# A change to a kernel

A Trainium2 kernel in raw Bass. Each change is traced through the code before it is run; then its result is given, and at the end why.

## The inputs

From the reference program:

~~~python
kernel_name = 'mk_xattn_ffn_d2_seqx_r4_843b65'
~~~

The reference program's inputs, by name, type and shape:

~~~text
x: float32 [2, 512, 256]
ctx_1024: float32 [2, 1024, 256]
fside_Bx16xSxS2_0: float32 [2, 16, 512, 1024]
fside_SxS2_0: float32 [512, 1024]
mask_1x1xSxS2_bk1: bool [1, 1, 512, 1024]
mask_BxS2_bf0: bool [2, 1024]
L0_xattn_Wq: float32 [256, 256]
L0_xattn_bq: float32 [256]
L0_xattn_Wk: float32 [256, 256]
L0_xattn_bk: float32 [256]
L0_xattn_Wv: float32 [256, 256]
L0_xattn_bv: float32 [256]
L0_xattn_Wo: float32 [256, 256]
L0_xattn_bo: float32 [256]
L0_ffn_router_w: float32 [256, 8]
L0_ffn_w0_kernel: float32 [8, 256, 1368]
L0_ffn_w1_kernel: float32 [8, 256, 1368]
L0_ffn_wo_kernel: float32 [8, 1368, 256]
L1_xattn_Wq: float32 [256, 256]
L1_xattn_bq: float32 [256]
L1_xattn_Wk: float32 [256, 256]
L1_xattn_bk: float32 [256]
L1_xattn_Wv: float32 [256, 256]
L1_xattn_bv: float32 [256]
L1_xattn_Wo: float32 [256, 256]
L1_xattn_bo: float32 [256]
L1_ffn_conf_w: float32 [8, 256]
L1_ffn_conf_b: float32 [8]
L1_ffn_gate_w: float32 [8, 1024, 256]
L1_ffn_up_w: float32 [8, 1024, 256]
L1_ffn_down_w: float32 [8, 256, 1024]
L1_ffn_wealth: float32 [8]
~~~

## The kernel

This version passes the check below. Parts that the changes do not touch are left out, as marked.

~~~python
from contextlib import ExitStack, contextmanager
import concourse.bass as bass
from concourse import mybir
F32 = mybir.dt.float32
BF16 = mybir.dt.bfloat16
U8 = mybir.dt.uint8
U32 = mybir.dt.uint32
I32 = mybir.dt.int32
ALU = mybir.AluOpType
ACT = mybir.ActivationFunctionType
AX = mybir.AxisListType
P = 128
B, SQ, SK, D = 2, 512, 1024, 256
NH, DH = 16, 16
# ... lines 15 to 17 left out
QT = SQ // P
KT = SK // P
HG = 4
NG = NH // HG
# ... lines 22 to 25 left out
BIG = float(2.0 ** 100)
EPS = 1e-5
K_PARTS = (0, 1, 0, 2, 0, 1)
Q_PARTS = (0, 0, 1, 0, 2, 1)
STACK = 6 * DH
N_DMA = 12
PADROW = STACK
# ... lines 33 to 38 stand in the diff
        self.nc, self.t, self.sems = nc, t, []
    def sem(self, name):
        s = self.nc.alloc_semaphore(name=name)
        self.sems.append(s)
        return s
# ... lines 44 to 52 left out
    def sb(self, ctx, name, shape, dt):
        return ctx.enter_context(self.nc.sbuf_tensor(name, shape, dt))
    def banks(self, ctx, name, n):
        return ctx.enter_context(self.nc.psum_tensor(name, [P, n, 512], F32))
def identities(pr, pool, zero, done):
# ... lines 58 to 62 left out
    nc.gpsimd.affine_select(out=pr.ident[:], in_=pr.ident[:], compare_op=ALU.not_equal, fill=1.0,
                            base=0, pattern=[[-1, P]], channel_multiplier=1).then_inc(done, 1)
    nc.gpsimd.affine_select(out=pr.lower[:], in_=pr.lower[:], compare_op=ALU.is_gt, fill=0.0,
                            base=0, pattern=[[1, P]], channel_multiplier=-1).then_inc(done, 1)
    pool.wait_ge(done, 2)
    nc.gpsimd.tensor_copy(pr.ident_bf[:], pr.ident[:]).then_inc(done, 1)
    for p in range(3):
        blk = slice(32 * p, 32 * p + 32)
        pool.wait_ge(done, 3 + p)
        nc.gpsimd.tensor_copy(pr.ident3[blk], pr.ident[blk, blk]).then_inc(done, 1)
    pool.wait_ge(done, 6)
def passed(eng, step):
    eng.sem_inc(step, 1)
class RowPass:
    def __init__(self, pr, c, l, m, tag):
        self.pr, self.l, self.m = pr, l, m
        self.junk = pr.sb(c, f"junk{tag}", [P, 2, 512], F32)
        self.ps = pr.banks(c, f"s_ps{tag}", 2)
        self.ready, self.done = pr.sem(f"s_ready{tag}"), pr.sem(f"mx_done{tag}")
        self.step = pr.sem(f"row_step{tag}")
    def scores(self, pe, jobs):
        for u, j in jobs:
            i, b = divmod(u, B)
            h, half, qt = j // 8, j % 8 // 4, j % 4
            pe.wait_ge(self.done, u * 32 + j + 1)
            pe.matmul(self.ps[:, j % 2], stack(self.pr.Q[b], MROW, i % 2, h, slice(qt * P, (qt + 1) * P)),
                      stack(self.pr.K[b], MROW, i % 2, h, slice(half * 512, (half + 1) * 512)),
                      start=True, stop=True).then_inc(self.ready, 1)
    def maxima(self, dve, jobs):
        mx = self.m.mx
        for u, j in jobs:
            b = u % B
            h, half, qt = j // 8, j % 8 // 4, j % 4
            dve.wait_ge(self.ready, u * 32 + j + 1)
            first = -4 * BIG
            if half:
                dve.wait_ge(self.done, u * 32 + j + 1 - 4 + 2)
                first = mx[:, b, h, qt, 0:1]
            passed(dve, self.step)
            self.pr.nc.vector.tensor_tensor_reduce(out=self.junk[:, j % 2], in0=self.ps[:, j % 2],
                                                   in1=self.m.bias_rows[:, qt, half * 512:(half + 1) * 512],
                                                   scale=1.0, scalar=first, op0=ALU.add, op1=ALU.max,
                                                   accum_out=mx[:, b, h, qt, half:half + 1]).then_inc(self.done, 1)
def row_plan(before):
    after = [(u, j) for u in range(1, NU) for j in range(32)]
    plan = {(-1, 0): after[:before]}
    at = before
    for u in range(NU):
        for kt in range(KT):
            n = 32 * u + 4 * (kt + 1) + AHEAD
            if u == 0:
                n = before + -(-(32 + AHEAD - before) * (kt + 1) // KT)
            plan[u, kt] = after[at:n]
            at = max(at, n)
# ... lines 117 to 166 stand in the diff
        ctxT = pr.sb(c, "ctxT", [P, DT, B * SK], F32)
        wk = pr.sb(c, "wk", [P, 2, DT, D], F32)
        bk = pr.sb(c, "bk", [P, 2, DT], F32)
        wv = pr.sb(c, "wv", [P, DT, D], F32)
        bv = pr.sb(c, "bv", [P, D], F32)
        wq = pr.sb(c, "wq0", [P, DT, D], F32)
        bq = pr.sb(c, "bq0", [P, DT], F32)
        mrow = pr.sb(c, "mask_rows", [P, QT, SK // 4], U32)
        mcol = pr.sb(c, "mask_cols", [P, KT, SQ // 4], U32)
# ... lines 176 to 178 left out
        rest = pr.sb(c, "kq_rest", [P, 3, 512], F32)
        const = pr.sb(c, "stack_const", [4, SK], BF16)
        mv = pr.sb(c, "an0_mv", [P, NT, 2], F32)
        var, root, rstd = (pr.sb(c, f"an0_{x}", [P, NT], F32) for x in ("var", "root", "rstd"))
# ... lines 183 to 189 stand in the diff
        wq_in, wv_in, m_in, const_in = (pr.sem(x) for x in ("wq_in", "wv_in", "m_in", "const_in"))
        id_zero, id_done, const_done, wq_done = (pr.sem(x) for x in ("id_zero", "id_done", "const_done", "wq_done"))
        s_stats, s_mv, s_var, s_root = (pr.sem(f"an0_{x}") for x in ("stats", "mv_done", "var_done", "root_done"))
        s_rstd, s_y, s_tr, s_yT = (pr.sem(f"an0_{x}") for x in ("rstd_done", "y", "tr", "yT"))
        ready, hi_done, rest_done = pr.sem("kq_ready"), pr.sem("kq_hi_done"), pr.sem("kq_rest_done")
# ... lines 195 to 202 left out
        NA = 6
        NV = B * KT
        JOBS = [(0, j) for j in range(32)] + [(1, j) for j in range(AHEAD)]
        PER = 3
        def part(n, p):
            kind, l, dt, ch = cells[n]
            return (k_parts if kind == "k" else m.q_parts)[:, p, dt, ch * 512:(ch + 1) * 512]
        def bias(n):
            kind, l, dt, ch = cells[n]
            return bk[:, l, dt:dt + 1] if kind == "k" else bq[:, dt:dt + 1]
        def jobs_of(r):
            return JOBS[PER * r:PER * (r + 1)] if r < NC - NA - 1 else JOBS[PER * r:]
        with nc.Block() as block:
            @block.sync
            def _(sp):
# ... lines 218 to 228 left out
                for b in range(B):
                    sp.dma_start(pr.K[b][STACK:ROWS].rearrange("p s h k -> p (s h) k"),
                                 const[:].unsqueeze(1).broadcast_to([4, 2 * HG, SK])).then_inc(const_in, 16)
                    sp.dma_start(pr.Q[b][PADROW:PADROW + 1].rearrange("p s h q -> p (s h) q"),
                                 const[1:2, 0:SQ].unsqueeze(1).broadcast_to([1, 2 * HG, SQ])).then_inc(const_in, 16)
# ... lines 234 to 271 left out
            def _(pool):
# ... lines 273 to 275 left out
                g.tensor_scalar(bq[:], bq[:], 0.25, None, ALU.mult).then_inc(wq_done, 1)
                g.tensor_scalar(wq[:], wq[:], 0.25, None, ALU.mult).then_inc(wq_done, 1)
# ... lines 278 to 280 left out
                def low(n):
                    if n < NA:
                        pool.wait_ge(rest_done, n + 1)
                    pool.wait_ge(mid_done, n + 1)
                    g.tensor_tensor(part(n, 2), rest[:, n % 3], part(n, 1), ALU.subtract).then_inc(lo_done, 1)
                for n in range(NA):
# ... lines 287 to 289 left out
                g.iota(pr.place[:], pattern=[[1, CAP]], base=0, channel_multiplier=0,
                       allow_small_or_imprecise_dtypes=True)
                top.fill(pool)
                for b in range(B):
                    g.memset(pr.V[b][:], 1.0)
                for n in range(NA, NC):
                    pool.wait_ge(full_done, n - NA + 1)
                    pool.wait_ge(hi_done, n + 1)
                    pool.wait_ge(lo_done, n - 2)
                    g.tensor_tensor(rest[:, n % 3], full[:, n % 2], part(n, 0), ALU.subtract).then_inc(drest_done, 1)
# ... lines 300 to 306 stand in the diff
                def cell(n):
                    kind, l, dt, ch = cells[n]
                    if kind == "k":
                        pe.wait_ge(wk_in[l], 32)
# ... lines 311 to 316 left out
                    if 3 <= n < NA + 3:
                        pe.wait_ge(rest_done, n - 2)
                    elif n >= NA + 3:
                        pe.wait_ge(full_done, n - 2 - NA)
                    if n >= NA + 3:
# ... lines 322 to 325 left out
                    mm.then_inc(ready, 1)
                def turn(half):
                    for j in range(2):
                        pe.wait_ge(s_y, 4 * half + 2 * j + 2)
                        if half:
                            pe.wait_ge(s_yT, j + 1)
                        for i in range(2):
                            for k in range(DT):
                                mm = pe.transpose(v_ps[:, j, (k * 2 + i) * P:(k * 2 + i + 1) * P],
                                                  pr.y[:, 4 * half + 2 * j + i, k * P:(k + 1) * P], pr.ident[:])
                        mm.then_inc(s_tr, 1)
# ... lines 337 to 348 left out
                turn(0)
                cell(2)
                cell(3)
                turn(1)
# ... lines 353 to 359 left out
                for r in range(NC - NA):
                    cell(NA + r)
                    if r < NV // 2:
                        value(NV // 2 + r)
                    if (1, 0) in jobs_of(r):
# ... lines 365 to 372 stand in the diff
                def keys_in(l):
                    act.dma_start(wk[:, l], t[f"wkT{l}"].rearrange("(t p) n -> p t n", p=P)).then_inc(wk_in[l], 16)
                    act.dma_start(bk[:, l], t[f"bk{l}"]).then_inc(wk_in[l], 16)
                keys_in(0)
                for i in range(4):
                    cols = slice(i * 512, (i + 1) * 512)
# ... lines 379 to 381 left out
                def deviation(half):
                    act.wait_ge(s_var, half + 1)
                    h = slice(half * NT // 2, (half + 1) * NT // 2)
                    a.activation(root[:, h], var[:, h], ACT.Sqrt).then_inc(s_root, 1)
                def turned_out(j):
                    act.wait_ge(s_tr, j + 1)
                    a.activation(pr.yT[:, :, 2 * j * P:2 * (j + 1) * P],
                                 v_ps[:, j % 2].rearrange("p (k n) -> p k n", k=DT), ACT.Copy).then_inc(s_yT, 1)
                def high(n):
                    kind, l, dt, ch = cells[n]
                    act.wait_ge(ready, n + 1)
                    if kind == "q":
# ... lines 394 to 397 left out
                def whole(n):
                    if n >= NA + 2:
                        act.wait_ge(drest_done, n - NA - 1)
                    a.activation(full[:, n % 2], kq_ps[:, n % 3], ACT.Identity, bias=bias(n)).then_inc(full_done, 1)
                def middle(n):
                    if n < NA:
                        act.wait_ge(rest_done, n + 1)
                    else:
                        act.wait_ge(drest_done, n - NA + 1)
                    a.activation(part(n, 1), rest[:, n % 3], ACT.Copy).then_inc(mid_done, 1)
# ... lines 408 to 427 left out
                a.activation(m.bias_hi[:], mcol[:].bitcast(U8), ACT.Copy, scale=-BIG)
                act.wait_ge(wk_in[1], 32)
                for n in range(NA, NC):
                    high(n)
                    whole(n)
# ... lines 433 to 441 stand in the diff
                def statistics(half):
                    h = slice(half * NT // 2, (half + 1) * NT // 2)
                    dve.wait_ge(x_in[half], 16)
                    for i in range(half * NT // 2, (half + 1) * NT // 2):
                        v.bn_stats(pr.stats[:, i], pr.x[:, i]).then_inc(s_stats, 1)
                    for i in range(half * NT // 2, (half + 1) * NT // 2):
                        dve.wait_ge(s_stats, i + 1)
                        v.bn_aggr(mv[:, i], pr.stats[:, i]).then_inc(s_mv, 1)
                    dve.wait_ge(s_mv, (half + 1) * NT // 2)
                    v.tensor_scalar(var[:, h], mv[:, h, 1], EPS, None, ALU.add).then_inc(s_var, 1)
                def normalise(half):
                    h = slice(half * NT // 2, (half + 1) * NT // 2)
                    dve.wait_ge(s_root, half + 1)
                    v.reciprocal(rstd[:, h], root[:, h]).then_inc(s_rstd, 1)
                    dve.wait_ge(s_rstd, 5 * half + 1)
                    v.tensor_tensor(root[:, h], rstd[:, h], rstd[:, h], ALU.mult).then_inc(s_rstd, 1)
                    dve.wait_ge(s_rstd, 5 * half + 2)
                    v.tensor_tensor(root[:, h], root[:, h], var[:, h], ALU.mult).then_inc(s_rstd, 1)
                    dve.wait_ge(s_rstd, 5 * half + 3)
                    v.tensor_scalar(root[:, h], root[:, h], -0.5, 1.5, ALU.mult, ALU.add).then_inc(s_rstd, 1)
                    dve.wait_ge(s_rstd, 5 * half + 4)
                    v.tensor_tensor(rstd[:, h], rstd[:, h], root[:, h], ALU.mult).then_inc(s_rstd, 1)
                    dve.wait_ge(s_rstd, 5 * half + 5)
                    for i in range(half * NT // 2, (half + 1) * NT // 2):
                        v.tensor_scalar(pr.y[:, i], pr.x[:, i], mv[:, i, 0:1], rstd[:, i:i + 1],
                                        ALU.subtract, ALU.mult).then_inc(s_y, 1)
                def remainder(n):
# ... lines 469 to 471 left out
                    v.scalar_tensor_tensor(out=rest[:, n % 3], in0=kq_ps[:, n % 3], scalar=bias(n), in1=part(n, 0),
                                           op0=ALU.add, op1=ALU.subtract).then_inc(rest_done, 1)
                def value_out(n):
                    dve.wait_ge(v_ready, n + 1)
                    v.tensor_tensor(m.vals[:, n], v_ps[:, n % 2, 0:D], bv[:], ALU.add).then_inc(v_done, 1)
                v.memset(m.mx[:], 0.0).then_inc(row.done, 2)
# ... lines 478 to 498 left out
class NormSteps:
    def __init__(self, pr, c, tag):
        self.pr, self.tag = pr, tag
        self.mv = pr.sb(c, f"{tag}_mv", [P, NT, 2], F32)
        self.rstd = pr.sb(c, f"{tag}_rstd", [P, NT], F32)
        self.var = pr.sb(c, f"{tag}_var", [P, NT], F32)
        self.root = pr.sb(c, f"{tag}_root", [P, NT], F32)
        self.s_var, self.s_root = pr.sem(f"{tag}_var_done"), pr.sem(f"{tag}_root_done")
        self.s_mv, self.s_rstd = (pr.sem(f"{tag}_{x}") for x in ("mv", "rstd"))
        self.s_y, self.s_tr, self.s_yT = (pr.sem(f"{tag}_{x}") for x in ("y", "tr", "yT"))
    def vector(self, dve):
        nc, pr = self.pr.nc, self.pr
# ... lines 511 to 515 left out
        nc.vector.tensor_tensor(self.root[:], self.rstd[:], self.rstd[:], ALU.mult).then_inc(self.s_rstd, 1)
        dve.wait_ge(self.s_rstd, 2)
        nc.vector.tensor_tensor(self.root[:], self.root[:], self.var[:], ALU.mult).then_inc(self.s_rstd, 1)
        dve.wait_ge(self.s_rstd, 3)
        nc.vector.tensor_scalar(self.root[:], self.root[:], -0.5, 1.5, ALU.mult, ALU.add).then_inc(self.s_rstd, 1)
        dve.wait_ge(self.s_rstd, 4)
        nc.vector.tensor_tensor(self.rstd[:], self.rstd[:], self.root[:], ALU.mult).then_inc(self.s_rstd, 1)
        dve.wait_ge(self.s_rstd, 5)
        for i in range(NT):
            nc.vector.tensor_scalar(pr.y[:, i], pr.x[:, i], self.mv[:, i, 0:1], self.rstd[:, i:i + 1],
                                    ALU.subtract, ALU.mult).then_inc(self.s_y, 1)
    def pool(self, pool):
        pool.wait_ge(self.s_mv, NT)
        self.pr.nc.gpsimd.tensor_scalar(self.var[:], self.mv[:, :, 1], EPS, None, ALU.add).then_inc(self.s_var, 1)
    def tensor(self, pe, ps, use=None):
# ... lines 531 to 543 left out
    def scalar(self, act, ps):
        act.wait_ge(self.s_var, 1)
        self.pr.nc.scalar.activation(self.root[:], self.var[:], ACT.Sqrt).then_inc(self.s_root, 1)
        for j in range(NT // 2):
            act.wait_ge(self.s_tr, j + 1)
            self.pr.nc.scalar.activation(self.pr.yT[:, :, 2 * j * P:2 * (j + 1) * P],
                                         ps[:, j % 2].rearrange("p (k n) -> p k n", k=DT),
                                         ACT.Copy).then_inc(self.s_yT, 1)
def k_stack(pr, sp, l, i, b):
    for r in range(6):
        sp.dma_start(pr.K[b][r * DH:(r + 1) * DH, bass.ds(i % 2, 1)].rearrange("d o h k -> d (o h) k"),
                     pr.t["k_scr"][l, K_PARTS[r], bass.ds(i * (HG * DH), HG * DH), b * SK:(b + 1) * SK]
                     .rearrange("(h d) k -> d h k", h=HG)).then_inc(pr.load[l][b], 16)
def q_stack(pr, sp, l, i, b):
    for r in range(6):
        sp.dma_start(pr.Q[b][r * DH:(r + 1) * DH, bass.ds(i % 2, 1)].rearrange("d o h k -> d (o h) k"),
                     pr.t["q_scr"][l, Q_PARTS[r], bass.ds(i * (HG * DH), HG * DH), b * SQ:(b + 1) * SQ]
                     .rearrange("(h d) k -> d h k", h=HG)).then_inc(pr.load[l][b], 16)
# ... lines 562 to 566 left out
def prepare_attention(pr, m):
    nc, t = pr.nc, pr.t
    l = 1
    with pr.stage() as c:
# ... lines 571 to 586 left out
        with nc.Block() as block:
            @block.sync
            def _(sp):
# ... lines 590 to 592 left out
                sp.dma_start(m.bias_rows[:], t["amask"].rearrange("(t p) k -> p t k", p=P)).then_inc(m.rows_in, 16)
# ... lines 594 to 597 left out
                for b in range(B):
                    sp.dma_start(pr.K[b][PADROW:PADROW + 1].rearrange("p s h k -> p (s h) k"),
                                 padbf[:, b].unsqueeze(1).broadcast_to([1, 2 * HG, SK])).then_inc(m.pad_in, 16)
# ... lines 601 to 607 left out
            def _(pool):
                norm.pool(pool)
                pool.wait_ge(p_in, 16)
                nc.gpsimd.tensor_scalar(padbf[:].rearrange("p b k -> p (b k)"), padin[:].bitcast(U8), -BIG, None,
                                        ALU.mult).then_inc(s_pad, 1)
# ... lines 613 to 625 left out
            def _(act):
                def middle(n):
                    dt, ch = divmod(n, CH)
                    act.wait_ge(q_rest, n + 1)
                    nc.scalar.activation(parts[:, 1, dt, ch * 512:(ch + 1) * 512], rest[:, n % 2],
                                         ACT.Copy).then_inc(q_mid, 1)
                norm.scalar(act, tps)
                act.wait_ge(w_in, 32)
                nc.scalar.activation(bq4[:], bq[:], ACT.Copy, scale=0.25).then_inc(b4, 1)
                act.wait_ge(b4, 1)
                for n in range(NQ):
                    dt, ch = divmod(n, CH)
# ... lines 638 to 640 left out
                    nc.scalar.activation(full[:, n % 2], qps[:, n % 4], ACT.Identity, bias=bq4[:, dt:dt + 1],
                                         scale=0.25).then_inc(q_full, 1)
                    nc.scalar.activation(parts[:, 0, dt, ch * 512:(ch + 1) * 512], qps[:, n % 4], ACT.Identity,
                                         bias=bq4[:, dt:dt + 1], scale=0.25).then_inc(q_hi, 1)
# ... lines 645 to 648 left out
            def _(dve):
                def low(n):
                    dt, ch = divmod(n, CH)
                    dve.wait_ge(q_mid, n + 1)
                    nc.vector.tensor_tensor(parts[:, 2, dt, ch * 512:(ch + 1) * 512], rest[:, n % 2],
                                            parts[:, 1, dt, ch * 512:(ch + 1) * 512], ALU.subtract).then_inc(q_lo, 1)
                norm.vector(dve)
                for n in range(NQ):
                    dt, ch = divmod(n, CH)
# ... lines 658 to 661 left out
                    nc.vector.tensor_tensor(rest[:, n % 2], full[:, n % 2],
                                            parts[:, 0, dt, ch * 512:(ch + 1) * 512], ALU.subtract).then_inc(q_rest, 1)
# ... lines 664 to 666 left out
class Mem:
    pass
def attend(pr, l, m):
    nc, t = pr.nc, pr.t
    with pr.stage() as c:
# ... lines 672 to 681 stand in the diff
        evac_done, v_copied = (pr.sem(f"{x}{l}") for x in ("evac_done", "v_copied"))
        v_ready, v_read, v_sum = (pr.sem(f"{x}{l}") for x in ("v1_ready", "v1_read", "v1_sum"))
        if l == 0:
# ... lines 685 to 691 stand in the diff
                if l == 1:
                    for n in range(1, DT * B):
                        queries_out(pr, sp, l, m, *divmod(n, B))
                    sp.wait_ge(m.q_out[1], 48)
                    q_stack(pr, sp, l, 0, 1)
# ... lines 697 to 713 left out
                for u in range(2 * B, NU):
                    sp.wait_ge(st_ready, (u - 3) * 16)
                    passed(sp, sp_step)
                    stacks(*divmod(u, B))
                if l == 0:
                    sp.wait_ge(cut_done, KT)
# ... lines 720 to 723 left out
            def _(pool):
                def values(u, i, b):
# ... lines 726 to 729 left out
                    nc.gpsimd.tensor_copy(V[b][:, :, :, 0:DH],
                                          m.vals[:, b * KT:(b + 1) * KT, bass.ds(i * (HG * DH), HG * DH)]
                                          .rearrange("p k (h d) -> p k h d", h=HG)).then_inc(v_copied, 1)
                def cut_mask(kt):
# ... lines 734 to 737 left out
                    nc.gpsimd.tensor_scalar(x, x, -BIG, None, ALU.max).then_inc(cut_step, 1)
# ... lines 739 to 743 left out
                    nc.gpsimd.tensor_tensor(x, x, part[0], ALU.subtract).then_inc(cut_step, 1)
                    pool.wait_ge(cut_step, kt * 4 + 3)
                    passed(pool, pool_step)
                    nc.gpsimd.tensor_copy(part[1], x).then_inc(cut_step, 1)
                    pool.wait_ge(cut_step, kt * 4 + 4)
# ... lines 749 to 770 stand in the diff
                nc.gpsimd.tensor_tensor(pr.x[:], pr.x[:], m.bo[:].unsqueeze(1).broadcast_to([P, NT, D]),
                                        ALU.add).then_inc(x_bias, 1)
                pool.wait_ge(x_bias, 1)
            @block.tensor
            def _(pe):
                pe.sem_inc(pv_done, 2)
                def head_scores(u, kt, h):
                    i, b = divmod(u, B)
# ... lines 779 to 785 stand in the diff
                    if l == 0:
                        mm = pe.matmul(st_ps[:, h], pr.ident_bf[:], m.bias_hi[:, kt], start=False, stop=True)
                    else:
                        for j in range(4):
                            mm = pe.matmul(st_ps[32 * j:32 * j + 32, h], pr.ident3[:], m.bias3[:, j, kt],
                                           start=False, stop=True)
                    if h % 2:
                        mm.then_inc(st_ready, 1)
                def weigh(u, kt):
# ... lines 795 to 798 left out
                    for h in range(HG):
                        mm = pe.matmul(o_ps[32 * h:32 * h + 32, 0], V[u % B][:, kt, h], prob[:, kt % 2, h],
                                       start=(kt == 0), stop=(kt == KT - 1))
# ... lines 802 to 810 left out
                if l == 0:
                    pe.sem_inc(row.ready, 32 + len(plan[-1, 0]))
                    pe.wait_ge(load[1], 16 * N_DMA)
                else:
                    pe.wait_ge(m.pad_in, 16 * B)
                    pe.wait_ge(m.ctx_in, 48)
# ... lines 817 to 824 stand in the diff
                def step(u, kt):
                    jobs = plan[u, kt]
                    for v, j in jobs:
                        if j == 0:
                            pe.wait_ge(load[v % B], (v // B + 1) * (16 * N_DMA))
                    if l == 0:
                        head_scores(u, kt, 0)
                        head_bias(kt, 0)
                        head_scores(u, kt, 1)
                        head_bias(kt, 1)
                        row.scores(pe, jobs[:1])
                        head_scores(u, kt, 2)
                        head_bias(kt, 2)
                        row.scores(pe, jobs[1:2])
                        head_scores(u, kt, 3)
                        head_bias(kt, 3)
# ... lines 841 to 858 stand in the diff
                for u in range(NU):
                    for kt in range(KT):
                        step(u, kt)
                weigh(NU - 1, KT - 1)
            @block.scalar
            def _(act):
                act.sem_inc(exp_done, 2)
                act.sem_inc(evac_done, 2)
                if l == 1:
# ... lines 868 to 875 stand in the diff
                    nc.scalar.activation(m.out[:, i, b], o_ps[:, 0], ACT.Copy).then_inc(evac_done, 1)
                for u in range(NU):
                    for kt in range(KT):
                        for hp in range(2):
                            if hp == 0:
                                act.wait_ge(pv_done, u * 8 + kt + 1)
                            act.wait_ge(st_ready, u * 16 + kt * 2 + hp + 1)
                            nc.scalar.activation(prob[:, kt % 2, 2 * hp:2 * hp + 2], st_ps[:, 2 * hp:2 * hp + 2],
# ... lines 884 to 898 stand in the diff
                    for kt in range(KT):
                        row.maxima(dve, plan[u, kt])
def project(pr, c, l, m):
    nc = pr.nc
# ... lines 903 to 906 left out
    o_ps = pr.banks(c, f"o_tok_ps{l}", 3)
    t_ps = pr.banks(c, f"o_T_ps{l}", 2)
    y_ps = pr.banks(c, f"y_ps{l}", 2)
    o_ready, sum_done, rec_done, o_done = (pr.sem(f"{x}{l}") for x in ("o_ready", "sum_done", "rec_done", "o_done"))
    t_ready, t_done, y_ready, x_done = (pr.sem(f"{x}{l}") for x in ("t_ready", "t_done", "y_ready", "x_done"))
    with nc.Block() as block:
        @block.tensor
        def _(pe):
            def to_tokens(i):
                b, q = divmod(i, QT)
# ... lines 917 to 946 left out
        def _(act):
            for i in range(NT):
# ... lines 949 to 951 left out
                nc.scalar.activation(oT[:, i % 2], t_ps[:, i % 2, 0:D].rearrange("p (k n) -> p k n", k=DT),
                                     ACT.Copy).then_inc(t_done, 1)
        @block.vector
        def _(dve):
            def add(i):
                dve.wait_ge(y_ready, i + 1)
                nc.vector.tensor_tensor(pr.x[:, i], pr.x[:, i], y_ps[:, i % 2, 0:D], ALU.add).then_inc(x_done, 1)
# ... lines 959 to 963 left out
            for i in range(NT):
# ... lines 965 to 973 left out
                nc.vector.tensor_tensor(o[:, i % 2].rearrange("p (h d) -> p h d", h=NH), heads[:, :, 0:DH],
                                        rec[:, i % 2].unsqueeze(2).broadcast_to([P, NH, DH]),
                                        ALU.mult).then_inc(o_done, 1)
# ... lines 977 to 984 left out
    m.bias_rows = pr.sb(c, f"bias_rows{l}", [P, QT, SK], F32 if l else BF16)
    m.mx = pr.sb(c, f"mx{l}", [P, 2, HG, QT, 2], F32)
    m.mneg = pr.sb(c, f"mneg{l}", [P, 2, 2 * QT], F32)
    m.mrest = pr.sb(c, f"mrest{l}", [P, 2, 2 * QT], F32)
    m.mpart = pr.sb(c, f"mpart{l}", [P, 2, 2 * QT, 4], BF16)
# ... lines 990 to 1015 left out
def moe_capacity(pr):
# ... lines 1017 to 1019 left out
    with pr.stage() as c:
# ... lines 1021 to 1032 left out
        with pr.stage() as c1:
# ... lines 1034 to 1038 left out
            first, second, amount = g3("first"), g3("second"), [g3("amount0"), g3("amount1")]
            top, low, gate, where = g2("top"), g2("low"), [g2("gate0"), g2("gate1")], g2("where")
# ... lines 1041 to 1051 left out
            with nc.Block() as block:
# ... lines 1053 to 1097 left out
                def _(act):
# ... lines 1099 to 1101 left out
                    for g in range(NT):
                        act.wait_ge(d_ready, g + 1)
                        nc.scalar.activation(ein[:, :, :, g * CAP:(g + 1) * CAP],
                                             dps[:, g % 2].rearrange("p (k e c) -> p k e c", k=DT, e=E0),
                                             ACT.Copy).then_inc(d_done, 1)
                    act.wait_ge(d_done, NT)
                @block.vector
                def _(dve):
# ... lines 1110 to 1116 left out
                    order = pr.desc[:].unsqueeze(1).broadcast_to([P, NT, E0])
# ... lines 1118 to 1123 left out
                    def keep(k, one_hot, counted):
                        link(v.tensor_scalar(tmp[:], counted, float(CAP), None, ALU.is_lt))
                        link(v.tensor_tensor(one_hot[:], one_hot[:], tmp[:], ALU.mult))
                        if k == 0:
                            v.tensor_copy(where[:], top[:]).then_inc(m1k_done, 1)
# ... lines 1129 to 1137 left out
                    v.tensor_tensor(raw[:], logits, over_e(top[:]), ALU.subtract).then_inc(x_sub, 1)
# ... lines 1139 to 1144 left out
                    v.tensor_scalar(only[:], first[:], -1.0, 1.0, ALU.mult, ALU.add).then_inc(m1_done, 1)
# ... lines 1146 to 1153 left out
                    for g in range(NT + 2):
                        if g < NT:
                            for k, dst in enumerate((comb, disp)):
                                v.tensor_tensor(dst[:, g], amount[k][:, g].unsqueeze(2).broadcast_to([P, E0, CAP]),
                                                spot[k][:, g].unsqueeze(1).broadcast_to([P, E0, CAP]),
                                                ALU.mult).then_inc(prod_done, 1)
                        if 1 <= g <= NT:
                            dve.wait_ge(prod_done, 2 * g)
                            v.tensor_tensor(comb[:, g - 1], comb[:, g - 1], disp[:, g - 1], ALU.add).then_inc(comb_done, 1)
# ... lines 1163 to 1180 left out
        with nc.Block() as block:
# ... lines 1182 to 1247 left out
            def _(dve):
                nc.vector.memset(eout[:, :, :, 0:1], 0.0).then_inc(e_copied, 2)
                with dve.Fori(0, E0 // 2) as i:
                    for s in range(2):
                        e = i * 2 + s
                        for j, (h0, hn) in enumerate(HJ):
                            dve.wait_ge(gelu_done, e * NJ + j + 1)
                            nc.vector.tensor_tensor(hid[0:hn, j], act_out[0:hn, j % 4], h_ps[0:hn, j % 4, 256:512],
                                                    ALU.mult).then_inc(hid_done, 1)
# ... lines 1257 to 1259 left out
                for g in range(NT):
                    dve.wait_ge(y_ready, g + 1)
                    nc.vector.tensor_tensor(pr.x[:, g], pr.x[:, g], y_ps[:, g % 2, 0:D], ALU.add).then_inc(y_done, 1)
                    dve.wait_ge(y_done, g + 1)
                    nc.vector.bn_stats(pr.stats[:, g], pr.x[:, g])
def moe_top2(pr):
    nc, t = pr.nc, pr.t
    with pr.stage() as c:
# ... lines 1268 to 1279 left out
        with pr.stage() as c1:
# ... lines 1281 to 1290 left out
            top, low = [g2("bid0"), g2("bid1")], g2("bid_low")
# ... lines 1292 to 1315 left out
            with nc.Block() as block:
# ... lines 1317 to 1367 left out
                def _(dve):
# ... lines 1369 to 1384 left out
                    v.tensor_tensor(bids[:], rps[:, 0, 0:NT * E1].rearrange("p (g e) -> p g e", g=NT), by_e(cb[:]),
                                    ALU.add).then_inc(z_done, 1)
# ... lines 1387 to 1394 left out
                    v.tensor_tensor(chosen[:], one[:, 0], one[:, 1], ALU.add).then_inc(c_done, 1)
                    v.tensor_tensor(low[:], top[1][:], top[0][:], ALU.subtract).then_inc(diff_done, 1)
# ... lines 1397 to 1404 left out
                    for i, step in enumerate((1, 2, 4)):
                        dst = run[i % 2]
                        v.tensor_copy(dst[:, 0:step], src[:, 0:step]).then_inc(run_done, 1)
                        v.tensor_tensor(dst[:, step:], src[:, step:], src[:, 0:NT - step], ALU.add).then_inc(run_done, 1)
# ... lines 1409 to 1419 left out
                    for i, step in enumerate((1, 2, 4)):
                        end = ends[i]
                        v.tensor_copy(end[:, 0:step], src[:, 0:step]).then_inc(run_done, 1)
                        v.tensor_tensor(end[:, step:], src[:, step:], src[:, 0:E1 - step], ALU.add).then_inc(run_done, 1)
# ... lines 1424 to 1436 left out
                    for k in range(2):
# ... lines 1438 to 1440 left out
                        for o, x in enumerate((high, low_t)):
                            v.tensor_tensor(hot_token[:, mine, o], hot_step[:, mine],
                                            x[:].unsqueeze(2).broadcast_to([P, NT, TILES]), ALU.mult).then_inc(hot_done, 1)
                        v.tensor_scalar(hot_token[:, mine, 2], hot_step[:, mine], float(k + 1), None,
                                        ALU.mult).then_inc(hot_done, 1)
# ... lines 1446 to 1477 left out
        def results_back(eng, k, half):
            eng.dma_start(back[:, k, half * HT:(half + 1) * HT],
                          t["row_scr"][(k + 1) * TOK + half * HT * P:(k + 1) * TOK + (half + 1) * HT * P]
                          .rearrange("(t p) d -> p t d", p=P)).then_inc(back_in[2 * k + half], 16)
        with nc.Block() as block:
# ... lines 1483 to 1519 left out
            def _(pe):
# ... lines 1521 to 1525 left out
                def up(T, w, bank, h, done):
# ... lines 1527 to 1531 left out
                    mm.then_inc(done, 1)
# ... lines 1533 to 1572 left out
            def _(dve):
# ... lines 1574 to 1577 left out
                def multiply(T, h):
                    dve.wait_ge(silu_done, T * 2 + h + 1)
                    dve.wait_ge(u_ready, T * 2 + h + 1)
                    nc.vector.tensor_tensor(prod[:, h], silu[:, h], gu_ps[:, 2 * h + 1], ALU.mult).then_inc(prod_done, 1)
# ... lines 1582 to 1591 left out
                for k in range(2):
                    for g in range(NT):
# ... lines 1594 to 1597 left out
                        nc.vector.scalar_tensor_tensor(out=pr.x[:, g], in0=back[:, k, g], scalar=share[k][:, g:g + 1],
                                                       in1=pr.x[:, g], op0=ALU.mult, op1=ALU.add).then_inc(x_done, 1)
def main_program(nc, t):
    with ExitStack() as ctx:
        pr = Prog(nc, t)
        pr.x = pr.sb(ctx, "x_tok", [P, NT, D], F32)
        pr.y = pr.sb(ctx, "y_tok", [P, NT, D], F32)
        pr.stats = pr.sb(ctx, "x_stats", [P, NT, 6], F32)
        pr.yT = pr.sb(ctx, "y_T", [P, DT, TOK], F32)
        pr.ident = pr.sb(ctx, "ident", [P, P], F32)
        pr.ident_bf = pr.sb(ctx, "ident_bf", [P, P], BF16)
        pr.ident3 = pr.sb(ctx, "ident3", [3 * 32, 32], BF16)
        pr.load = [[pr.sem(f"kq_in{l}{b}") for b in range(B)] for l in range(2)]
        pr.lower = pr.sb(ctx, "lower", [P, P], F32)
        pr.ones = pr.sb(ctx, "ones", [P, P], F32)
        pr.desc = pr.sb(ctx, "desc", [P, 8], F32)
        pr.place = pr.sb(ctx, "place", [P, CAP], F32)
# ... lines 1615 to 1666 left out
    for k, (shape, dt) in SCRATCH.items():
# ... lines 1668 to 1671 left out
~~~

## The check

Each version is built for the chip and then run in the instruction-level simulator with its race detector on. The run must end, and the outputs must be finite and agree with the reference within bounds. A version can fail by a data race, a semaphore race, a deadlock, NaN or inf, wrong values, a read of memory that it has not written, or a refusal by the build. The simulator fills memory that was never written with NaN and refuses most reads of bytes that still belong to an earlier tile.

## Change 1, to the kernel above

~~~diff
--- before.py
+++ after.py
@@ -33,6 +33,7 @@
 MROW = STACK + 1
 ROWS = STACK + 4
 AHEAD = 12
+TURN_AT = (3, 6)
 NU = NG * B
 class Prog:
     def __init__(self, nc, t):
@@ -117,50 +118,120 @@
     return plan
 def stack(X, rows, k, h, cols):
     return X[0:rows, bass.ds(k, 1), h, cols].rearrange("r o c -> r (o c)")
-class MaxSteps:
-    def __init__(self, pr, c, m, tag, first):
-        self.pr, self.m, self.first = pr, m, first
-        self.ps = c.enter_context(pr.nc.psum_tensor(f"m_ps{tag}", [P, 1024], BF16))
-        self.init, self.chain, self.cut_done = (pr.sem(f"{x}{tag}") for x in ("mpart_init", "chain", "mp_done"))
-        self.turned, self.row_done = pr.sem(f"mt_done{tag}"), pr.sem(f"mrow_done{tag}")
+class RowRing:
+    BANKS = 3
+    def __init__(self, pr, c, l, m, first, plan):
+        self.pr, self.l, self.m, self.first = pr, l, m, first
+        self.junk = pr.sb(c, f"junk{l}", [P, self.BANKS, 512], F32)
+        self.ps = pr.banks(c, f"s_ps{l}", self.BANKS)
+        self.ready, self.done = pr.sem(f"s_ready{l}"), pr.sem(f"mx_done{l}")
+        self.init, self.chain, self.cut_done = (pr.sem(f"{x}{l}") for x in ("mpart_init", "chain", "mp_done"))
+        self.turned, self.row_done = pr.sem(f"mt_done{l}"), pr.sem(f"mrow_done{l}")
+        order = []
+        if first == 0:
+            order += [("job", 0, j) for j in range(32)] + [("turn", 0, 0), ("turn", 0, 1)]
+        for u in range(NU):
+            for kt in range(KT):
+                order += [("job", *x) for x in plan[u, kt][:3]]
+                if u + 1 < NU and kt in TURN_AT:
+                    order.append(("turn", u + 1, TURN_AT.index(kt)))
+                order += [("job", *x) for x in plan[u, kt][3:]]
+        self.order, self.place = order, {x: n for n, x in enumerate(order)}
+    def bank(self, *x):
+        return self.place[x] % self.BANKS
+    def free(self, pe, *x):
+        n = self.place[x] - self.BANKS
+        if n >= 0:
+            kind, u, i = self.order[n]
+            if kind == "job":
+                pe.wait_ge(self.done, u * 32 + i + 1)
+            else:
+                pe.wait_ge(self.row_done, (u - self.first) * 2 + i + 1)
+    def scores(self, pe, jobs):
+        for u, j in jobs:
+            i, b = divmod(u, B)
+            h, half, qt = j // 8, j % 8 // 4, j % 4
+            self.free(pe, "job", u, j)
+            pe.matmul(self.ps[:, self.bank("job", u, j)],
+                      stack(self.pr.Q[b], MROW, i % 2, h, slice(qt * P, (qt + 1) * P)),
+                      stack(self.pr.K[b], MROW, i % 2, h, slice(half * 512, (half + 1) * 512)),
+                      start=True, stop=True).then_inc(self.ready, 1)
+    def maxima(self, dve, jobs):
+        mx = self.m.mx
+        for u, j in jobs:
+            b = u % B
+            h, half, qt = j // 8, j % 8 // 4, j % 4
+            dve.wait_ge(self.ready, u * 32 + j + 1)
+            first = -4 * BIG
+            if half:
+                dve.wait_ge(self.done, u * 32 + j + 1 - 4)
+                first = mx[:, b, h, qt, 0:1]
+            self.pr.nc.vector.tensor_tensor_reduce(out=self.junk[:, self.bank("job", u, j)],
+                                                   in0=self.ps[:, self.bank("job", u, j)],
+                                                   in1=self.m.bias_rows[:, qt, half * 512:(half + 1) * 512],
+                                                   scale=1.0, scalar=first, op0=ALU.add, op1=ALU.max,
+                                                   accum_out=mx[:, b, h, qt, half:half + 1]).then_inc(self.done, 1)
     def fill(self, pool):
         self.pr.nc.gpsimd.memset(self.m.mpart[:], 1.0).then_inc(self.init, 1)
         pool.wait_ge(self.init, 1)
-    def cut(self, pool, row, u, b, c2):
-        g, m = self.pr.nc.gpsimd, self.m
-        hs = slice(2 * c2, 2 * c2 + 2)
+    def cut(self, pool, u, b, c2):
         k = (u - self.first) * 2 + c2
-        pool.wait_ge(row.done, u * 32 + 2 + 16 * (c2 + 1))
+        pool.wait_ge(self.done, u * 32 + 16 * (c2 + 1))
         if k >= 2:
             pool.wait_ge(self.row_done, k - 1)
-        g.tensor_scalar(m.mneg[:, c2].rearrange("p (h q) -> p h q", h=2), m.mx[:, b, hs, :, 1],
-                        -BIG / 2, -1.0, ALU.max, ALU.mult).then_inc(self.chain, 1)
-        pool.wait_ge(self.chain, k * 4 + 1)
-        g.tensor_copy(m.mpart[:, c2, :, 1], m.mneg[:, c2]).then_inc(self.chain, 1)
-        pool.wait_ge(self.chain, k * 4 + 2)
-        g.tensor_tensor(m.mrest[:, c2], m.mneg[:, c2], m.mpart[:, c2, :, 1], ALU.subtract).then_inc(self.chain, 1)
-        pool.wait_ge(self.chain, k * 4 + 3)
-        g.tensor_copy(m.mpart[:, c2, :, 2], m.mrest[:, c2]).then_inc(self.chain, 1)
-        pool.wait_ge(self.chain, k * 4 + 4)
-        g.tensor_tensor(m.mpart[:, c2, :, 3], m.mrest[:, c2], m.mpart[:, c2, :, 2],
-                        ALU.subtract).then_inc(self.cut_done, 1)
+        split_max(self.pr, pool, self.m, b, c2, k, self.chain, self.cut_done)
     def turn(self, pe, u, c2):
-        k = (u - self.first) * 2 + c2
-        pe.wait_ge(self.cut_done, k + 1)
-        if k >= 1:
-            pe.wait_ge(self.row_done, k)
+        pe.wait_ge(self.cut_done, (u - self.first) * 2 + c2 + 1)
+        self.free(pe, "turn", u, c2)
+        out = self.ps[:, self.bank("turn", u, c2)].bitcast(BF16)
         for q in range(2 * QT):
-            mm = pe.transpose(self.ps[STACK:ROWS, q * P:(q + 1) * P], self.m.mpart[:, c2, q], self.pr.ident_bf[:])
+            mm = pe.transpose(out[STACK:ROWS, q * P:(q + 1) * P], self.m.mpart[:, c2, q], self.pr.ident_bf[:])
         mm.then_inc(self.turned, 1)
     def write(self, act, u, c2):
         i, b = divmod(u, B)
         act.wait_ge(self.turned, (u - self.first) * 2 + c2 + 1)
         rows = self.pr.Q[b][STACK:ROWS, bass.ds(i % 2, 1), 2 * c2:2 * c2 + 2]
         self.pr.nc.scalar.activation(rows.rearrange("p o h q -> p (o h q)"),
-                                     self.ps[STACK:ROWS, :], ACT.Copy).then_inc(self.row_done, 1)
+                                     self.ps[:, self.bank("turn", u, c2)].bitcast(BF16)[STACK:ROWS],
+                                     ACT.Copy).then_inc(self.row_done, 1)
     def written(self, pe, u, c2):
         if u >= self.first:
             pe.wait_ge(self.row_done, (u - self.first) * 2 + c2 + 1)
+def split_max(pr, pool, m, b, c2, k, chain, cut_done):
+    g = pr.nc.gpsimd
+    g.tensor_scalar(m.mneg[:, c2].rearrange("p (h q) -> p h q", h=2), m.mx[:, b, 2 * c2:2 * c2 + 2, :, 1],
+                    -BIG / 2, -1.0, ALU.max, ALU.mult).then_inc(chain, 1)
+    pool.wait_ge(chain, k * 4 + 1)
+    g.tensor_copy(m.mpart[:, c2, :, 1], m.mneg[:, c2]).then_inc(chain, 1)
+    pool.wait_ge(chain, k * 4 + 2)
+    g.tensor_tensor(m.mrest[:, c2], m.mneg[:, c2], m.mpart[:, c2, :, 1], ALU.subtract).then_inc(chain, 1)
+    pool.wait_ge(chain, k * 4 + 3)
+    g.tensor_copy(m.mpart[:, c2, :, 2], m.mrest[:, c2]).then_inc(chain, 1)
+    pool.wait_ge(chain, k * 4 + 4)
+    g.tensor_tensor(m.mpart[:, c2, :, 3], m.mrest[:, c2], m.mpart[:, c2, :, 2], ALU.subtract).then_inc(cut_done, 1)
+class FirstMax:
+    def __init__(self, pr, c, m):
+        self.pr, self.m = pr, m
+        self.ps = c.enter_context(pr.nc.psum_tensor("m_ps_first", [P, 1024], BF16))
+        self.init, self.chain, self.cut_done, self.turned, self.row_done = (
+            pr.sem(f"{x}_first") for x in ("mpart_init", "chain", "mp_done", "mt_done", "mrow_done"))
+    def fill(self, pool):
+        self.pr.nc.gpsimd.memset(self.m.mpart[:], 1.0).then_inc(self.init, 1)
+        pool.wait_ge(self.init, 1)
+    def cut(self, pool, row, c2):
+        pool.wait_ge(row.done, 2 + 16 * (c2 + 1))
+        split_max(self.pr, pool, self.m, 0, c2, c2, self.chain, self.cut_done)
+    def turn(self, pe, c2):
+        pe.wait_ge(self.cut_done, c2 + 1)
+        if c2:
+            pe.wait_ge(self.row_done, 1)
+        for q in range(2 * QT):
+            mm = pe.transpose(self.ps[STACK:ROWS, q * P:(q + 1) * P], self.m.mpart[:, c2, q], self.pr.ident_bf[:])
+        mm.then_inc(self.turned, 1)
+    def write(self, act, c2):
+        act.wait_ge(self.turned, c2 + 1)
+        self.pr.nc.scalar.activation(self.pr.Q[0][STACK:ROWS, 0, 2 * c2:2 * c2 + 2].rearrange("p h q -> p (h q)"),
+                                     self.ps[STACK:ROWS, :], ACT.Copy).then_inc(self.row_done, 1)
 def opening(pr, m):
     nc, t = pr.nc, pr.t
     with pr.stage() as c:
@@ -183,7 +254,7 @@
         kq_ps = pr.banks(c, "kq_ps", 3)
         v_ps = pr.banks(c, "v_ps", 2)
         row = RowPass(pr, c, 0, m, "_first")
-        top = MaxSteps(pr, c, m, "_first", 0)
+        top = FirstMax(pr, c, m)
         x_in = [pr.sem(f"x_in{i}") for i in range(2)]
         wk_in = [pr.sem(f"wk_in{l}") for l in range(2)]
         ctx_in = [pr.sem(f"ctx_in{i}") for i in range(4)]
@@ -300,7 +371,7 @@
                     if n > NA:
                         low(n - 1)
                     if n - NA in (7, 12):
-                        top.cut(pool, row, 0, 0, (n - NA) // 12)
+                        top.cut(pool, row, (n - NA) // 12)
                 low(NC - 1)
             @block.tensor
             def _(pe):
@@ -365,8 +436,8 @@
                         pe.wait_ge(pr.load[0][1], 16 * N_DMA)
                     row.scores(pe, jobs_of(r))
                     if r == 9:
-                        top.turn(pe, 0, 0)
-                top.turn(pe, 0, 1)
+                        top.turn(pe, 0)
+                top.turn(pe, 1)
             @block.scalar
             def _(act):
                 a = nc.scalar
@@ -433,9 +504,9 @@
                     if n > NA:
                         middle(n - 1)
                     if n - NA == 10:
-                        top.write(act, 0, 0)
+                        top.write(act, 0)
                 middle(NC - 1)
-                top.write(act, 0, 1)
+                top.write(act, 1)
             @block.vector
             def _(dve):
                 v = nc.vector
@@ -672,10 +743,10 @@
         K, Q, V, load = pr.K, pr.Q, pr.V, pr.load[l]
         prob = pr.sb(c, f"prob{l}", [P, 2, HG, SQ], F32)
         mx = m.mx
-        row = RowPass(pr, c, l, m, l)
+        plan = row_plan(AHEAD if l == 0 else 0)
+        row = RowRing(pr, c, l, m, 1 - l, plan)
         st_ps = pr.banks(c, f"st_ps{l}", 4)
         o_ps = pr.banks(c, f"o_ps{l}", 1)
-        top = MaxSteps(pr, c, m, l, 1 - l)
         x_bias = pr.sem(f"x_bias{l}")
         st_ready, exp_done, pv_done = (pr.sem(f"{x}{l}") for x in ("st_ready", "exp_done", "pv_done"))
         pool_step, sp_step = (pr.sem(f"{x}_step{l}") for x in ("pool", "sp"))
@@ -685,7 +756,6 @@
             cols = pr.sb(c, "mask1_cols", [P, KT, SQ], F32)
             cparts = pr.sb(c, "mask1_parts", [P, 3, KT, SQ], BF16)
             cols_in, cut_step, cut_done, cut_out = (pr.sem(x) for x in ("cols_in", "cut_step", "cut_done", "cut_out"))
-        plan = row_plan(AHEAD if l == 0 else 0)
         with nc.Block() as block:
             @block.sync
             def _(sp):
@@ -749,22 +819,22 @@
                     passed(pool, pool_step)
                     nc.gpsimd.tensor_tensor(part[2], x, part[1], ALU.subtract).then_inc(cut_done, 1)
                 if l == 1:
-                    top.fill(pool)
+                    row.fill(pool)
                     pool.wait_ge(m.ctx_in, 48)
                     for n in range(4):
                         pool.wait_ge(v_read, 4 * n + 4)
                         nc.gpsimd.tensor_tensor(m.vals[:, 4 * n:4 * n + 4], m.vals[:, 4 * n:4 * n + 4],
                                                 m.bv[:].unsqueeze(1).broadcast_to([P, 4, D]),
                                                 ALU.add).then_inc(v_sum, 1)
-                    top.cut(pool, row, 0, 0, 0)
-                    top.cut(pool, row, 0, 0, 1)
+                    row.cut(pool, 0, 0, 0)
+                    row.cut(pool, 0, 0, 1)
                 values(0, 0, 0)
                 for u in range(NU):
                     if u + 1 < NU:
                         i, b = divmod(u + 1, B)
                         values(u + 1, i, b)
-                        top.cut(pool, row, u + 1, b, 0)
-                        top.cut(pool, row, u + 1, b, 1)
+                        row.cut(pool, u + 1, b, 0)
+                        row.cut(pool, u + 1, b, 1)
                     if l == 0:
                         cut_mask(u)
                 pool.wait_ge(m.wo_in, 32)
@@ -779,7 +849,7 @@
                     if h % 2 == 0:
                         pe.wait_ge(exp_done, u * 16 + kt * 2 + h // 2 + 1)
                         if kt == 0:
-                            top.written(pe, u, h // 2)
+                            row.written(pe, u, h // 2)
                     pe.matmul(st_ps[:, h], stack(K[b], ROWS, i % 2, h, slice(kt * P, (kt + 1) * P)),
                               stack(Q[b], ROWS, i % 2, h, slice(0, SQ)), start=True, stop=False)
                 def head_bias(kt, h):
@@ -817,8 +887,8 @@
                     for n in range(B * KT):
                         row.scores(pe, [(0, 2 * n), (0, 2 * n + 1)])
                         value(n)
-                    top.turn(pe, 0, 0)
-                    top.turn(pe, 0, 1)
+                    row.turn(pe, 0, 0)
+                    row.turn(pe, 0, 1)
                     pe.wait_ge(load[1], 16 * N_DMA)
                     pe.wait_ge(m.bias3_in, 48)
                     pe.wait_ge(v_read, B * KT)
@@ -841,18 +911,16 @@
                         row.scores(pe, jobs[2:3])
                     else:
                         head_scores(u, kt, 0)
+                        row.scores(pe, jobs[:1])
                         head_scores(u, kt, 1)
-                        row.scores(pe, jobs[:1])
-                        head_bias(kt, 0)
-                        head_bias(kt, 1)
                         head_scores(u, kt, 2)
                         row.scores(pe, jobs[1:2])
                         head_scores(u, kt, 3)
                         row.scores(pe, jobs[2:3])
-                        head_bias(kt, 2)
-                        head_bias(kt, 3)
-                    if u + 1 < NU and kt in (3, 6):
-                        top.turn(pe, u + 1, kt // 6)
+                        for h in range(HG):
+                            head_bias(kt, h)
+                    if u + 1 < NU and kt in TURN_AT:
+                        row.turn(pe, u + 1, TURN_AT.index(kt))
                     if kt or u:
                         weigh(*divmod(u * KT + kt - 1, KT))
                     row.scores(pe, jobs[3:])
@@ -868,8 +936,8 @@
                     for n in range(B * KT):
                         act.wait_ge(v_ready, n + 1)
                         nc.scalar.activation(m.vals[:, n], st_ps[:, n % 4, 0:D], ACT.Copy).then_inc(v_read, 1)
-                    top.write(act, 0, 0)
-                    top.write(act, 0, 1)
+                    row.write(act, 0, 0)
+                    row.write(act, 0, 1)
                 def evacuate(u):
                     i, b = divmod(u, B)
                     act.wait_ge(pv_done, u * 8 + KT + 2)
@@ -884,15 +952,14 @@
                                                  ACT.Exp).then_inc(exp_done, 1)
                         if kt == 0 and u:
                             evacuate(u - 1)
-                        if u + 1 < NU and kt in (3, 6):
-                            top.write(act, u + 1, kt // 6)
+                        if u + 1 < NU and kt in TURN_AT:
+                            row.write(act, u + 1, TURN_AT.index(kt))
                 evacuate(NU - 1)
             @block.vector
             def _(dve):
                 if l == 0:
-                    dve.sem_inc(row.done, 2 + 32 + len(plan[-1, 0]))
+                    dve.sem_inc(row.done, 32 + len(plan[-1, 0]))
                 else:
-                    nc.vector.memset(mx[:], 0.0).then_inc(row.done, 2)
                     dve.wait_ge(m.rows_in, 16)
                     row.maxima(dve, [(0, j) for j in range(32)])
                 for u in range(NU):
~~~

### Trace

**Step 1, the diff in order.**
- `TURN_AT = (3, 6)` replaces two literals.
- `MaxSteps` (own bank `m_ps`) becomes `RowRing`: `ps` and `junk` with 3 slots, semaphores `ready`, `done`, `init`, `chain`, `cut_done`, `turned`, `row_done`, plus a list `order` whose position mod 3 gives the bank. `passed(dve, self.step)` is gone and the +2 bias of `done` is gone.
- `split_max` holds the five Pool operations; `FirstMax` serves the opening.
- `opening`: calls lose arguments.
- `attend`: `row`/`top` merge, `plan` moves up, Pool/PE/ACT calls are renamed.
- `step`, l = 1: scores and biases are reordered.
- DVE: `sem_inc` is 32+12; the l = 1 memset of `mx` is gone.

**Step 2, PSUM space.** Before, `attend` held 2 + 4 + 1 banks plus `m_ps` ([P, 1024] bf16 = 2048 B, one bank) = 8. After: 3 + 4 + 1 = 8, which is exactly what PSUM has. SBUF: `junk` grows from 4096 to 6144 B per partition. The total cannot be formed from the printed lines; growth is 2 KiB.

**Step 3, FirstMax.** `cut` receives `(n - NA) // 12`: 7 gives 0 and 12 gives 1. It waits `row.done` ≥ 18, then 34; RowPass keeps the memset's +2, so these mean 16 and 32 jobs. The old `k >= 2` wait never fired here. `turn(pe, 1)` waits `row_done` ≥ 1, as the single bank needs. `chain` reaches 4, then starts at `k*4 + 1` = 5; the four increments per k match. `Q[0][STACK:ROWS, 0, ...]` is the old slice with i = 0. Unchanged in effect.

**Step 4, does `order` match what PE issues?** For l = 1, `first` = 0: PE issues `(0, 2n), (0, 2n+1)` for 16 values, then turns (0,0), (0,1). `order` has 32 jobs and two turns: positions 0..31, 32, 33. In `step`, jobs[:1], [1:2], [2:3] come first, then `row.turn`, then jobs[3:]; `order` takes `[:3]`, the turn, `[3:]`. For l = 0, `first` = 1, so the list begins with `plan[0,0]`, and the 12 early jobs belong to the opening. It matches for both.

**Step 5, counts for l = 0.** PE adds 44 to `ready`, DVE adds 44 to `done`. Job (1,12) is position 0: no free wait, in a fresh ring. Its maximum waits `ready` ≥ 45, and, since 12 % 8 // 4 = 1, `done` ≥ 41, i.e. job 8, finished in the opening. Can PE pass a bank check too early? Job (1,15) is position 3 and waits `done` ≥ 45, which is 44 plus job 12. Correct. The cut for u = 1 waits `done` ≥ 48, i.e. job (1,15).

**Step 6, bank reuse across turns.** l = 0, u = 0: four jobs per trip. kt = 3 has positions 12, 13, 14, turn at 15, job at 16. The turn uses bank 0 and waits on position 12's `done`. Position 18 (second job of kt = 4) waits `row_done` ≥ 1, so ACT has read the bank. `junk[0]` was last written at position 12; the chain position 12 → turn → write → position 18's `ready` orders DVE's next write. A PSUM collision of DVE or ACT with PE is closed by `free`.

**Step 7, deadlock at the turns.** l = 1, u = 0: bounds 6, 11, 17, 22, 28, 33, 39, 44. At kt = 3 the turn needs jobs through index 15, issued at kt = 2. At kt = 6 it needs index 31, issued at kt = 5. The tightest spot: kt = 6 has 6 jobs, so the third job after the turn waits for `row_done` of (1,1) inside the same step. ACT writes after the two exps of kt = 6. Those need `st_ready` of this step, whose biases PE issued before the turn, and `pv_done` ≥ 7, i.e. five `weigh`s beyond the initial 2, the fifth issued in step 5. No cycle. At u = 6, `plan` runs dry at kt = 5; the turn for u = 7 waits only on past jobs. Pool at l = 1 reaches its first cuts after 16 `v_read`s, whose `value(n)` calls precede PE's turns.

**Step 8, reordered scores.** `head_scores(u, kt, 2)` now precedes all biases. Does it need an exp of its own step? It waits `exp_done` ≥ 16u + 2kt + 2; with initial 2 that is 2kt exps of this u, all from earlier steps. Each head has its own bank of `st_ps`, so four open groups do not clear each other's bits, given the per-bank zero region the Trainium skill's PSUM page states. `then_inc(st_ready)` at h = 1 and 3 keeps its order.

**Step 9, `mx` and the removed memset.** Pool reads `[..., 1]`; DVE reads `[..., 0:1]` after `done` ≥ u·32 + j − 3, exactly job j − 4. All 32 entries of a b are written by `accum_out` before cut 1. Whether `accum_out` itself is read is not printed, but the start value arrives as `scalar=first`, so an overwrite is expected; later u would otherwise fold in old maxima. Overwriting by u + 2: (3,0) is index 64, issued at u = 1, kt = 5, after PE waited on `cut_done` for u = 1. Ordered.

**Step 10, `mpart` and Q rows.** `cut` k waits `row_done` ≥ k − 1, so transposes of k − 2 have finished. At l = 0 column 0 keeps the opening's 1.0; at l = 1 `row.fill` writes it. The write into Q rows 96..99 touches row 96, which jobs read; the cut waited for those jobs' maxima.

**Step 11, operands.** `ps[:, bank].bitcast(BF16)` gives [P, 1024]; eight transposes of 128 columns fill it. Output starts at partition 96, a legal column tile, with the input's dtype. ACT reads bf16 from PSUM, which any-dtype reads permit. Dropping `passed` removes only an increment of a semaphore that no printed line waits on; both real waits stay.

**Step 12, weighing.** No ordering, count or bank fault follows from the printed lines. The riskiest new access is the turn sharing a ring bank with the scores; it is closed by `pe.wait_ge(self.row_done, (u - self.first) * 2 + i + 1)` and the matching `order`. Residual risks are the unseen SBUF total and the unset `mx` at l = 1. The forecast is a pass.

Verdict before the run: it passes the check (chance of passing: 85 in 100).

### Result

The version passed the check. It also gave the right result on a Trainium2 chip.

## Why change 1 passed

A near version failed with a data race:

~~~text
RaceCondition: Single-core race (core 0)
WRITE(junk0) without proper synchronization with prior op WRITE(junk0) which is DVE instruction #149, but this WRITE is only synchronized with DVE instructions through #148.
Prior Instruction I-3387 : DVE TENSOR_TENSOR_REDUCE_ADD_MAX wait:S[mx_done0]>=41 out=[dt.float32@junk0_set:[[1024, 128], [1, 512]], dt.float32@mx0_set+41:[[64, 128], [1, 1]]] in=[dt.float32@s_ps0_set:[[1536, 128], [1, 512]], dt.bfloat16@bias_rows0_set+512:[[4096, 128], [1, 512]], dt.float32@mx0_set+40:[[64, 128], [1, 1]], 1] isa_opcode=174 verify=True op_name=TENSOR_TENSOR_REDUCE_ADD_MAX rd1_en=True subdim=0 shape=CustomDveShape.TTSS imm2=0.0 row=1 perf_max=0 stateful=False 
[cut]
~~~

From that version to this one:

~~~diff
--- before.py
+++ after.py
@@ -123,5 +123,5 @@
     def __init__(self, pr, c, l, m, first, plan):
         self.pr, self.l, self.m, self.first = pr, l, m, first
-        self.junk = pr.sb(c, f"junk{l}", [P, 2, 512], F32)
+        self.junk = pr.sb(c, f"junk{l}", [P, self.BANKS, 512], F32)
         self.ps = pr.banks(c, f"s_ps{l}", self.BANKS)
         self.ready, self.done = pr.sem(f"s_ready{l}"), pr.sem(f"mx_done{l}")
@@ -167,5 +167,6 @@
                 dve.wait_ge(self.done, u * 32 + j + 1 - 4)
                 first = mx[:, b, h, qt, 0:1]
-            self.pr.nc.vector.tensor_tensor_reduce(out=self.junk[:, j % 2], in0=self.ps[:, self.bank("job", u, j)],
+            self.pr.nc.vector.tensor_tensor_reduce(out=self.junk[:, self.bank("job", u, j)],
+                                                   in0=self.ps[:, self.bank("job", u, j)],
                                                    in1=self.m.bias_rows[:, qt, half * 512:(half + 1) * 512],
                                                    scale=1.0, scalar=first, op0=ALU.add, op1=ALU.max,
~~~

The place most easily broken is the reuse of `junk`, which nothing printed reads but every maximum writes. With three PSUM banks, `free` makes a job wait for the ring entry three places back. The path "old maximum increments `done`, PE passes `free`, matmul increments `ready`, DVE waits on `ready`" therefore orders two maxima three places apart, not two.

The passing version indexes `junk` by `self.bank("job", u, j)` with `self.BANKS` slots, so each junk slot repeats only when its PSUM bank does, turns included.

The near version kept `self.junk[:, j % 2]`. Its message names a prior write that waited `mx_done0` ≥ 41: job (1,12), since 32 + 12 + 1 − 4 = 41. The later write is likely job (1,14), the next in slot 0. It sits at ring position 2, where `free` adds no wait. Its own `done` wait is 43, met by the 44 that DVE adds to `done` at the start, so nothing covers job (1,12).

In the earlier kernel, `RowPass.scores` waits `done` ≥ `u * 32 + j + 1` with a +2 start, which is job j − 2; that protected `j % 2`. The deciding rule, that two DVE writes of the same bytes need proper synchronization between them, comes from the message. The Trainium skill's PSUM page calls the VectorE queue strict FIFO; with the junk unread, harm on a chip is unlikely, but the near version was not run there.

The trace in hindsight. The forecast was right. Step 6 decided it: the path through `ready` orders DVE's next write of `junk[0]`. It was worked only at the turn; steady reuse follows from step 5's wait of `done` ≥ 45 for job (1,15), but step 5 never names `junk`. The need for three slots rather than two was not drawn out. Step 2 left the SBUF total open and step 9 left the unset `mx` open; the pass in the simulator and the right result on the chip settle the space and show no trouble from `mx`. Step 10's "keeps the opening's 1.0" and step 7's `pv_done` counts rest partly on left-out lines.

To carry over. When a ring of PSUM banks grows from two to three and its reuse wait moves back with it, check every other buffer that relied on the old wait distance, even scratch output that is never read, and check that its slot index follows the same ring position.
